# A change to a kernel

A Trainium2 kernel in raw Bass. Each change is traced through the code before it is run; then its result is given, and at the end why.

## The inputs

The reference program's inputs, by name, type and shape:

~~~text
L0_attn_x: float32 [4, 512, 512]
L0_attn_wq_a: float32 [128, 512]
L0_attn_q_a_ln_w: float32 [128]
L0_attn_wq_b: float32 [4096, 128]
L0_attn_wkv_a: float32 [96, 512]
L0_attn_kv_a_ln_w: float32 [32]
L0_attn_wkv_b: float32 [6144, 32]
L0_attn_wo: float32 [512, 4096]
L0_ffn_w_gate: float32 [1376, 512]
L0_ffn_w_up: float32 [1376, 512]
L0_ffn_w_down: float32 [512, 1376]
L0_c: float32 [4, 512]
L0_wmod: float32 [512, 3072]
~~~

## The kernel

This version passes the check below. Parts that the changes do not touch are left out, as marked.

~~~python
from contextlib import ExitStack
import concourse.bass as bass
from concourse import mybir
F32 = mybir.dt.float32
F32R = mybir.dt.float32r
I32 = mybir.dt.int32
BF16 = mybir.dt.bfloat16
ALU = mybir.AluOpType
ACT = mybir.ActivationFunctionType
AX = mybir.AxisListType
P = 128
B, S, D = 4, 512, 512
H, NOPE, ROPE, VD, KVR, QR = 32, 64, 64, 128, 32, 128
HALF = ROPE // 2
I = 1376
TC = S // P
KC = D // P
IC = (I + P - 1) // P
HG = 4
G = H // HG
QD = KVR + ROPE
QW = HG * QD
QA = QR + KVR + ROPE
TRI = P * TC * (TC + 1) // 2
ONE = 1
NEG = -3.0e38
EPS_LN, EPS_RMS, EPS_BIT = 1e-5, 1e-6, 1e-5
MSCALE = 0.1 * 4.852030263919617 + 1.0
SCALE = (NOPE + ROPE) ** -0.5 * MSCALE * MSCALE
SC_ORDER = [3, 2, 0, 1]
SC_BANK = {3: (0, 0), 2: (1, 0), 0: (1, 384), 1: (0, 0)}
P_OFF = {3: 0, 2: 512, 0: 896, 1: 1024}
T_OFF = {0: 0, 1: 512, 3: 896, 2: 1024}
PTS_COLS = {("act", False): (S, TRI), ("dve", False): (0, S), ("act", True): (0, 2 * S), ("dve", True): (2 * S, TRI)}
DVE_AFTER = {1: (0, 1), 2: (2, 3), 5: (4,), 6: (5,)}
OUT_AT = {1: [(0, [0])], 2: [(0, [1])], 3: [(0, [2])], 4: [(0, [3])], 5: [(0, [4, 5]), (1, [0])],
          6: [(0, [6]), (1, [1, 2])], 7: [(1, [3, 4])]}
OUT_BANK = (7, 5, 0, 1)
ROW_BANK = (4, 5, 2, 3)
def rows_of(ic):
    return min(P, I - ic * P)
def adaln_block(nc, x, wa, wqn, wkn, wqp, wv, wo, wg, wu, wd, qln, kvln, cT, wmod, cos, sin2, out, mod_dram):
    top = [(nc.sbuf_base + 31) // 32 * 32]
    def place(name, shape, dt=F32, at=None):
        size = 2 if dt is BF16 else 4
        for n in shape[1:]:
            size *= n
        off = top[0] if at is None else at
        t = nc.alloc_sbuf_tensor_at(name, list(shape), dt, offset=off)
        end = (off + size + 31) // 32 * 32
        assert end <= nc.sbuf_usable_end, name
        if at is None:
            top[0] = end
        return t, end
    ident, _ = place("ident", (P, P))
    ones, _ = place("ones", (P, P))
    mask, _ = place("mask", (P, S))
    cos_sb, _ = place("cos_sb", (P, TC, HALF))
    sin_sb, _ = place("sin_sb", (P, TC, 2, HALF))
    junk, e = place("junk", (P, IC * D // 4 // 2), at=top[0])
    below, _ = place("below", (P, 2, KC * I // 4), at=e)
    g_sb, _ = place("g_sb", (P, G, D))
    wq_sb, _ = place("wq_sb", (P, G * QW))
    wa_sb, _ = place("wa_sb", (P, KC, QA))
    kvln_sb, _ = place("kvln_sb", (P, KVR))
    qln_sb, _ = place("qln_sb", (P, 1))
    gate_raw, _ = place("gate_raw", (P, KC, I), at=top[0])
    gate_w, _ = place("gate_w", (P, KC, I), F32R)
    up_raw, _ = place("up_raw", (P, KC, I), at=top[0])
    up_w, _ = place("up_w", (P, KC, I), F32R)
    down_raw, _ = place("down_raw", (P, IC, D), at=top[0])
    down_w, _ = place("down_w", (P, IC, D), F32R)
    bit, _ = place("bit", (P, 32))
    mod_all, _ = place("mod_all", (P, 4, KC, B))
    x_sb, _ = place("x_sb", (P, TC, D))
    wqn_t, _ = place("wqn_t", (NOPE, H, QR), at=top[0])
    ut_sb, _ = place("ut_sb", (P, TC, 2 * D))
    wkn_t, _ = place("wkn_t", (NOPE, H, KVR), at=top[0])
    ga_sb, _ = place("ga_sb", (P, D))
    gb_sb, _ = place("gb_sb", (P, D))
    mod_a, _ = place("mod_a", (P, 2, KC))
    mod_c, _ = place("mod_c", (P, 2, KC))
    qnT, _ = place("qnT", (P, S))
    kt_sb, _ = place("kt_sb", (P, TC, QD))
    k_hi, _ = place("k_hi", (P, S), F32R)
    k_lo, _ = place("k_lo", (P, S), F32R)
    small_a, _ = place("small_a", (P, 96))
    small_c, _ = place("small_c", (P, 96))
    shared = top[0]
    q_hi, e = place("q_hi", (P, 2, S), F32R, at=shared)
    q_lo, e = place("q_lo", (P, 2, S), F32R, at=e)
    rot, e = place("rot", (P, 2, 2, 2, HG, HALF), at=e)
    rb, e = place("rb", (P, 2, TC, HG, KVR), at=e)
    pr, e = place("pr", (P, 2, TRI), at=e)
    pts, e = place("pts", (P, HG, TRI), at=e)
    rsb, e = place("rsb", (P, S), at=e)
    qs, e = place("qs", (P, 2, TC, HG, QD), at=e)
    stat, e = place("stat", (P, 64), at=e)
    wo_g, e = place("wo_g", (P, HG, D), at=e)
    wv_g, e = place("wv_g", (P, HG, KVR), at=e)
    below_p, e = place("below_p", (P, IC * D // H), BF16, at=e)
    xn, e = place("xn", (P, TC, D), at=shared)
    h2, e = place("h2", (P, KC, S), at=e)
    xn_a, hT = xn, h2
    stage, _ = place("stage", (P, 2, KC, 2 * D), at=e)
    h2_hi, e = place("h2_hi", (P, KC, S), F32R, at=e)
    h2_lo, e = place("h2_lo", (P, KC, S), F32R, at=e)
    gcopy, e = place("gcopy", (P, 2, S), at=e)
    inter, e = place("inter", (P, 2, S), at=e)
    i_hi, e = place("i_hi", (P, 2, S), F32R, at=e)
# ... lines 111 to 113 left out
    scr, e = place("scr", (P, TC, QR), at=e)
    krot, e = place("krot", (P, 2, TC, 2, HALF), at=e)
    mrow, _ = place("mrow", (B, 6, D), at=e)
    c_t, ce_t, cs_t = small_c[:, 0:16], small_c[:, 16:32], small_c[:, 32:48]
    ctx = ExitStack()
    ps = ctx.enter_context(nc.psum_tensor("ps", [P, 8, 512], F32))
    def sem(name):
        return ctx.enter_context(nc.semaphore(name))
    su_w = [sem(f"su_w{i}") for i in range(3)]
    su_stage = [sem(f"su_stage{i}") for i in range(2)]
    su_const = sem("su_const")
    su_c = sem("su_c")
    su_qk = sem("su_qk")
    su_wqp = sem("su_wqp")
    su_wa = sem("su_wa")
    su_id = sem("su_id")
    su_exp = sem("su_exp")
    su_silu = sem("su_silu")
    su_modps = sem("su_modps")
    su_modsb = sem("su_modsb")
    su_gate = sem("su_gate")
    su_gst = sem("su_gst")
    su_mt = sem("su_mt")
    su_wqps = sem("su_wqps")
    su_wqsb = sem("su_wqsb")
    gw_in = sem("gw_in")
    gw_used = sem("gw_used")
    g_done = sem("g_done")
    below_done = sem("below_done")
    tern_done = sem("tern_done")
    su_sum = sem("su_sum")
    su_sumps = sem("su_sumps")
    su_bit = sem("su_bit")
    su_tern = sem("su_tern")
    su_pad = sem("su_pad")
    su_modall = sem("su_modall")
    waits_passed = sem("waits_passed")
    x_in = sem("x_in")
    ga_in = sem("ga_in")
# ... lines 153 to 205 left out
    from_one = [x2_done, y_done, yp_done, y_out, s_done, av_done, pts_act, pts_dve, rsb_done, qg_abs, qg_rot, qh_done,
                ql_done, s_red, ut_done, q_tr, in_done, gw_used, g_done, below_done, tern_done]
    def alone(eng):
        eng.sem_inc(waits_passed, 1)
    x_v = x.rearrange("b (t p) d -> b p t d", p=P)
    out_v = out.rearrange("b (t p) d -> b p t d", p=P)
    N_CHAIN_A, N_CHAIN_C = 50, 48
    def rsqrt(dve, link, linked, y, v, a, t, eps):
        link(dve.tensor_scalar(a, v, eps, None, ALU.add))
        linked()
        link(dve.tensor_scalar(t.bitcast(I32), a.bitcast(I32), 1, None, ALU.logical_shift_right))
# ... lines 217 to 219 left out
        for _ in range(3):
# ... lines 221 to 226 left out
    def linker(eng, chain, base):
        n = [0]
        def link(ins):
            n[0] += 1
            ins.then_inc(chain, 1)
        def linked():
            eng.wait_ge(chain, base + n[0])
        return n, link, linked
    def pe_rows(pe, bb, half, pair):
        pe.wait_ge(xa_done, (bb + 1) * TC)
        for k in range(2 * half, 2 * half + 2):
            for t in range(TC):
                m = pe.transpose(ps[:, pair + k % 2, t * P:(t + 1) * P], xn_a[:, t, k * P:(k + 1) * P], ident[:])
            m.then_inc(tra_done, 1)
    def pe_latents(pe, bb, pair):
        pe.wait_ge(hT_done, (bb + 1) * KC)
        for t in range(TC):
            for k in range(KC):
                m = pe.matmul(ps[:, pair + t // 2, (t % 2) * 256:(t % 2) * 256 + QA], hT[:, k, t * P:(t + 1) * P],
                              wa_sb[:, k, :], start=(k == 0), stop=(k == KC - 1))
        m.then_inc(qa_ps, 1)
    def pe_latents_t(pe, bb, pair):
        pe.wait_ge(tok_done, (bb + 1) * 2)
        for t in range(TC):
            m = pe.transpose(ps[:, pair, t * P:(t + 1) * P], qtok[:, t, :], ident[:])
        m.then_inc(lat_tr, 1)
        for t in range(TC):
            m = pe.transpose(ps[0:QD, pair + 1, t * P:(t + 1) * P], kt_sb[:, t, :], ident[:])
        m.then_inc(lat_tr, 1)
    def act_rows(act, bb, half, pair):
        if half == 0:
            act.wait_ge(moda_done, bb + 1)
        for k in range(2 * half, 2 * half + 2):
            act.wait_ge(tra_done, bb * KC + k + 1)
            act.activation(hT[:, k, :], ps[:, pair + k % 2, :], ACT.Identity, bias=mod_a[:, 0, k:k + 1],
                           scale=mod_a[:, 1, k:k + 1]).then_inc(hT_done, 1)
    def act_latents(act, bb, pair):
        act.wait_ge(qa_ps, bb + 1)
        act.activation(qa_sb[:].rearrange("p (a t) n -> p a t n", a=2),
                       ps[:, pair:pair + 2, :].rearrange("p a (t n) -> p a t n", t=2)[:, :, :, 0:QA],
                       ACT.Copy).then_inc(qa_done, 1)
    def act_latents_t(act, bb, pair):
        act.wait_ge(lat_tr, bb * 2 + 1)
        act.activation(qnT[:], ps[:, pair, :], ACT.Copy, scale=qln_sb[:, 0:1]).then_inc(qnT_done, 1)
        act.wait_ge(lat_tr, bb * 2 + 2)
        act.activation(k_hi[0:QD, :], ps[0:QD, pair + 1, :], ACT.Copy).then_inc(kh_done, 1)
    def dve_projections(dve, bb):
        n, link, linked = linker(dve, chain_a, bb * N_CHAIN_A)
        mv = small_a[:, 24:32].rearrange("p (t e) -> p t e", e=2)
        def modulation():
            dve.tensor_copy(mod_a[:], mod_all[:, 0:2, :, bb]).then_inc(moda_done, 1)
        def statistics():
            dve.wait_ge(x_in, (bb + 1) * 16)
            for t in range(TC):
                link(dve.bn_stats(small_a[:, 6 * t:6 * t + 6], x_sb[:, t, :]))
        def root():
            linked()
            alone(dve)
            for t in range(TC):
                link(dve.bn_aggr(small_a[:, 24 + 2 * t:26 + 2 * t], small_a[:, 6 * t:6 * t + 6]))
            linked()
            rsqrt(dve, link, linked, small_a[:, 32:36], mv[:, :, 1], small_a[:, 64:68], small_a[:, 72:76], EPS_LN)
        def rows():
            for t in range(TC):
                dve.tensor_scalar(xn_a[:, t, :], x_sb[:, t, :], small_a[:, 24 + 2 * t:25 + 2 * t],
                                  small_a[:, 32 + t:33 + t], ALU.subtract, ALU.mult).then_inc(xa_done, 1)
        def norms():
            dve.wait_ge(qa_done, bb + 1)
            for t in range(TC):
                link(dve.tensor_tensor_reduce(scr[:, t, :], qa_sb[:, t, 0:QR], qa_sb[:, t, 0:QR], 1.0 / QR, 0.0,
                                              ALU.mult, ALU.add, small_a[:, 40 + t:41 + t]))
                link(dve.tensor_tensor_reduce(krot[:, 0, t, 0, :], qa_sb[:, t, QR:QR + KVR],
                                              qa_sb[:, t, QR:QR + KVR], 1.0 / KVR, 0.0,
                                              ALU.mult, ALU.add, small_a[:, 44 + t:45 + t]))
            linked()
            rsqrt(dve, link, linked, small_a[:, 48:56], small_a[:, 40:48], small_a[:, 64:72], small_a[:, 72:80],
                  EPS_RMS)
        def latents():
            for t in range(TC):
                link(dve.tensor_scalar(qtok[:, t, :], qa_sb[:, t, 0:QR], small_a[:, 48 + t:49 + t], None, ALU.mult))
                link(dve.scalar_tensor_tensor(kt_sb[:, t, 0:KVR], qa_sb[:, t, QR:QR + KVR],
                                              small_a[:, 52 + t:53 + t], kvln_sb[:], ALU.mult, ALU.mult))
            xk = qa_sb[:, :, QR + KVR:QA].rearrange("p t (e j) -> p t e j", e=2)
            link(dve.tensor_tensor(krot[:, 0], xk, cos_sb[:].unsqueeze(2).broadcast_to((P, TC, 2, HALF)), ALU.mult))
            link(dve.tensor_tensor(krot[:, 1], xk, sin_sb[:], ALU.mult))
            linked()
            dve.tensor_tensor(kt_sb[:, :, KVR:KVR + HALF], krot[:, 0, :, 0], krot[:, 1, :, 1],
                              ALU.add).then_inc(tok_done, 1)
            dve.tensor_tensor(kt_sb[:, :, KVR + HALF:QD], krot[:, 0, :, 1], krot[:, 1, :, 0],
                              ALU.add).then_inc(tok_done, 1)
            assert n[0] == N_CHAIN_A, n[0]
        return [modulation, statistics, root, rows, norms, latents]
    def dve_key_low(dve, bb, pair):
        dve.wait_ge(kh_done, bb + 1)
        dve.tensor_tensor(k_lo[0:QD, :], ps[0:QD, pair + 1, :], k_hi[0:QD, :].bitcast(F32),
                          ALU.subtract).then_inc(kl_done, 1)
    with nc.Block() as block:
        @block.sync
        def _(sp):
            for s_ in from_one:
                sp.sem_inc(s_, ONE)
            sp.dma_start(c_t, cT).then_inc(su_c, 16)
            wmod_v = wmod.rearrange("(k p) n -> p k n", p=P)
            sp.dma_start(stage[:, 0], wmod_v[:, :, 0:1024]).then_inc(su_stage[0], 16)
            sp.dma_start(x_sb[:], x_v[0]).then_inc(x_in, 16)
            sp.dma_start(stage[:, 1], wmod_v[:, :, 1024:2048]).then_inc(su_stage[1], 16)
            sp.wait_ge(su_modps, 2)
            sp.dma_start(stage[:, 0], wmod_v[:, :, 2048:3072]).then_inc(su_stage[0], 16)
            sp.dma_start(gate_raw[:], wg.rearrange("(k p) n -> p k n", p=P)).then_inc(su_w[0], 16)
            sp.dma_start(wqn_t[:], wqn).then_inc(su_qk, 16)
            sp.dma_start(wkn_t[:], wkn).then_inc(su_qk, 16)
            sp.dma_start(wa_sb[:], wa.rearrange("(k p) n -> p k n", p=P)).then_inc(su_wa, 16)
            sp.dma_start(cos_sb[:], cos.rearrange("(t p) j -> p t j", p=P)).then_inc(su_const, 16)
            sp.dma_start(sin_sb[:], sin2.rearrange("(t p) e j -> p t e j", p=P)).then_inc(su_const, 16)
            sp.dma_start(qln_sb[:], qln).then_inc(su_const, 16)
            sp.dma_start(kvln_sb[:], kvln.partition_broadcast(P)).then_inc(su_const, 16)
            sp.dma_start(up_raw[:], wu.rearrange("(k p) n -> p k n", p=P)).then_inc(su_w[1], 16)
            sp.dma_start(wq_sb[:].rearrange("p (g a n) -> p g a n", g=G, a=3)[:, :, 1:3, :], wqp).then_inc(su_wqp, 16)
            sp.wait_ge(su_pad, 1)
            sp.dma_start(down_raw[:, 0:IC - 1, :],
                         wd[0:(IC - 1) * P, :].rearrange("(k p) n -> p k n", p=P)).then_inc(su_w[2], 16)
            sp.dma_start(down_raw[0:rows_of(IC - 1), IC - 1, :], wd[(IC - 1) * P:, :]).then_inc(su_w[2], 16)
            sp.wait_ge(su_gate, 4)
            sp.dma_start(mod_dram, mrow[:]).then_inc(su_gst, 16)
            sp.wait_ge(su_gst, 16)
            sp.wait_ge(su_wqp, 16)
            sp.wait_ge(su_wqps, 2)
            sp.dma_start(ga_sb[:], mod_dram[0, 2 * D:3 * D].partition_broadcast(P)).then_inc(ga_in, 16)
            sp.dma_start(gb_sb[:], mod_dram[0, 5 * D:6 * D].partition_broadcast(P)).then_inc(gb_in, 16)
        @block.gpsimd
        def _(pool):
            pool.memset(ident[:], 0.0).then_inc(su_id, 1)
            pool.memset(ones[:], 1.0).then_inc(su_id, 1)
            pool.memset(mask[:], 0.0).then_inc(su_id, 1)
            pool.memset(down_raw[:, IC - 1, :], 0.0).then_inc(su_pad, 1)
            pool.wait_ge(su_id, 3)
            pool.affine_select(out=ident[:], in_=ident[:], compare_op=ALU.not_equal, fill=1.0, base=0,
                               pattern=[[-1, P]], channel_multiplier=1).then_inc(su_id, 1)
            pool.affine_select(out=mask[:], in_=mask[:], compare_op=ALU.is_ge, fill=NEG, base=S - P,
                               pattern=[[-1, S]], channel_multiplier=1).then_inc(su_id, 1)
        @block.scalar
        def _(act):
            act.wait_ge(su_c, 16)
            act.activation(ce_t, c_t, ACT.Exp, scale=-1.0).then_inc(su_exp, 1)
            def sums(n, raw, need):
                act.wait_ge(su_w[n], need)
                flat = raw[:].rearrange("p a b -> p (a b)")
                q = flat.shape[1] // 4
                for i in range(4):
                    if 4 * n + i >= 1:
                        act.wait_ge(su_sum, 4 * n + i)
                    act.activation(junk[:].bitcast(BF16)[:, 0:q], flat[:, i * q:(i + 1) * q], ACT.Abs,
                                   accum_out=bit[:, 4 * n + i:4 * n + i + 1]).then_inc(su_sum, 1)
            def queries(i):
                act.wait_ge(su_wqps, i + 1)
                act.activation(wq_sb[:].rearrange("p (g a n) -> p g a n", g=G, a=3)[:, 4 * i:4 * i + 4, 0, :],
                               ps[:, 3 - i, :].rearrange("p (g n) -> p g n", g=4), ACT.Copy).then_inc(su_wqsb, 1)
            sums(0, gate_raw, 16)
            act_rows(act, 0, 0, 4)
            act_rows(act, 0, 1, 6)
            act_latents(act, 0, 4)
            queries(0)
            sums(1, up_raw, 16)
            act.wait_ge(su_const, 64)
            act_latents_t(act, 0, 6)
            sums(2, down_raw, 32)
            queries(1)
        @block.tensor
        def _(pe):
            def modulation(i):
                pe.wait_ge(su_stage[i % 2], 16 * (i // 2 + 1))
                for n in range(2):
                    if 2 * i + n >= 2:
                        pe.wait_ge(su_modsb, 2 * i + n - 1)
                    for k in range(KC):
                        m = pe.matmul(ps[0:B, n, :], cs_t[:, k * B:(k + 1) * B], stage[:, i % 2, k, n * D:(n + 1) * D],
                                      start=(k == 0), stop=(k == KC - 1))
                    m.then_inc(su_modps, 1)
            def weight_sum(n):
                pe.wait_ge(su_sum, 4 * n + 4)
                pe.matmul(ps[:, 0, n * 4:n * 4 + 4], ones[:], bit[:, 4 * n:4 * n + 4], start=True,
                          stop=True).then_inc(su_sumps, 1)
            pe.wait_ge(su_silu, 3)
            modulation(0)
            modulation(1)
            pe.wait_ge(su_id, 5)
            pe_rows(pe, 0, 0, 4)
            pe_rows(pe, 0, 1, 6)
            modulation(2)
            pe.wait_ge(su_modsb, 6)
            for n, a in enumerate((0, 1, 3, 4)):
                for k in range(KC):
                    i = (n * KC + k) * B
                    m = pe.transpose(ps[:, 2, i:i + B], mrow[:, a, k * P:(k + 1) * P], ident[0:B, 0:B])
            m.then_inc(su_mt, 1)
            def queries(i):
                for h in range(i * H // 4, (i + 1) * H // 4):
                    m = pe.matmul(ps[:, 3 - h // 16, (h % 16) * KVR:(h % 16 + 1) * KVR], wqn_t[:, h, :],
                                  wkn_t[:, h, :], start=True, stop=True)
                if i % 2 == 1:
                    m.then_inc(su_wqps, 1)
            pe.wait_ge(su_qk, 32)
            queries(0)
            weight_sum(0)
            pe.wait_ge(su_wa, 16)
            pe_latents(pe, 0, 4)
            queries(1)
            pe.wait_ge(su_modall, 1)
            queries(2)
            pe_latents_t(pe, 0, 6)
            queries(3)
            for n in (1, 2):
                pe.wait_ge(su_bit, 5 * n - 4)
                weight_sum(n)
        @block.vector
        def _(dve):
            dve.wait_ge(su_exp, 1)
            dve.tensor_scalar(ce_t, ce_t, 1.0, None, ALU.add).then_inc(su_silu, 1)
            dve.wait_ge(su_silu, 1)
            dve.reciprocal(cs_t, ce_t).then_inc(su_silu, 1)
            dve.wait_ge(su_silu, 2)
            dve.tensor_tensor(cs_t, cs_t, c_t, ALU.mult).then_inc(su_silu, 1)
            def modulation(i):
                dve.wait_ge(su_modps, i + 1)
                dve.tensor_copy(mrow[:, i, :], ps[0:B, i % 2, :]).then_inc(su_modsb, 1)
            def thresholds(n):
                dve.wait_ge(su_sumps, n + 1)
                dve.tensor_reduce(bit[:, 12 + n:13 + n], ps[:, 0, n * 4:n * 4 + 4], AX.X, ALU.add).then_inc(su_bit, 1)
                dve.wait_ge(su_bit, n * 5 + 1)
                dve.tensor_scalar(bit[:, 15 + n:16 + n], bit[:, 12 + n:13 + n], 1.0 / (I * D), None,
                                  ALU.mult).then_inc(su_bit, 1)
                dve.wait_ge(su_bit, n * 5 + 2)
                dve.tensor_scalar(bit[:, 18 + n:19 + n], bit[:, 15 + n:16 + n], EPS_BIT, 0.5, ALU.add,
                                  ALU.mult).then_inc(su_bit, 1)
                if n == 0:
                    dve.tensor_copy(bit[:, 24:25], bit[:, 15:16]).then_inc(su_bit, 1)
                else:
                    dve.tensor_tensor(bit[:, 24 + n:25 + n], bit[:, 23 + n:24 + n], bit[:, 15 + n:16 + n],
                                      ALU.mult).then_inc(su_bit, 1)
                dve.wait_ge(su_bit, n * 5 + 3)
                dve.tensor_scalar(bit[:, 21 + n:22 + n], bit[:, 18 + n:19 + n], -1.0, None, ALU.mult).then_inc(su_bit, 1)
            def ternary(n, raw, w):
                rf, wf = (a[:].rearrange("p a b -> p (a b)") for a in (raw, w))
                q = rf.shape[1] // 4
                for i in range(4):
                    sl = slice(i * q, (i + 1) * q)
                    done = (4 * n + i) * 2
                    if done >= 4:
                        dve.wait_ge(su_tern, done - 2)
                    dve.tensor_scalar(below[:, i % 2, :], rf[:, sl], bit[:, 21 + n:22 + n], None,
                                      ALU.is_lt).then_inc(su_tern, 1)
                    dve.wait_ge(su_tern, done + 1)
                    dve.scalar_tensor_tensor(wf[:, sl], rf[:, sl], bit[:, 18 + n:19 + n], below[:, i % 2, :],
                                             ALU.is_gt, ALU.subtract).then_inc(su_tern, 1)
            shifts, statistics, root, rows, norms, latents = dve_projections(dve, 0)
            statistics()
            root()
            rows()
            for i in range(6):
                modulation(i)
            dve.wait_ge(su_mt, 1)
            dve.tensor_copy(mod_all[:].rearrange("p a k b -> p (a k b)"), ps[:, 2, 0:4 * KC * B]).then_inc(su_modall, 1)
            dve.wait_ge(su_modall, 1)
            scales = mod_all[:].rearrange("p (e f) k b -> p e f (k b)", f=2)[:, :, 1, :]
            dve.tensor_scalar(scales, scales, 1.0, None, ALU.add).then_inc(su_modall, 1)
            dve.wait_ge(su_modall, 2)
            shifts()
            gates = mrow[:].rearrange("b (e f) n -> b e f n", e=2)[:, :, 2, :]
            size = mrow[:].rearrange("b (e f) n -> b e f n", e=2)[:, :, 0, :]
            dve.scalar_tensor_tensor(size, gates, -1.0, gates, ALU.mult, ALU.max).then_inc(su_gate, 1)
            dve.wait_ge(su_gate, 1)
            dve.tensor_scalar(gates, gates, 0.0, 2.0, ALU.is_ge, ALU.mult).then_inc(su_gate, 1)
            dve.wait_ge(su_gate, 2)
            dve.tensor_scalar(gates, gates, -1.0, None, ALU.add).then_inc(su_gate, 1)
            dve.wait_ge(su_gate, 3)
            dve.scalar_tensor_tensor(gates, size, 0.25, gates, ALU.max, ALU.mult).then_inc(su_gate, 1)
            thresholds(0)
            dve.wait_ge(su_bit, 5)
            ternary(0, gate_raw, gate_w)
            norms()
            dve.wait_ge(su_const, 64)
            latents()
            dve_key_low(dve, 0, 6)
            thresholds(1)
            dve.wait_ge(su_bit, 10)
            ternary(1, up_raw, up_w)
            thresholds(2)
            dve.wait_ge(su_bit, 15)
            dve.wait_ge(su_tern, 16)
    def low(eng, b, t):
        eng.wait_ge(h2hi_done, b * TC + t + 1)
        cols = slice(t * P, (t + 1) * P)
        eng.tensor_tensor(h2_lo[:, :, cols], h2[:, :, cols], h2_hi[:, :, cols].bitcast(F32),
                          ALU.subtract).then_inc(h2lo_done, 1)
    def steps(eng, b, step):
        with eng.Fori(0, H // 8 - 1) as it:
            for j in range(8):
                step(b * H + it * 8, b * G + it * 2, it * 2, j, False)
        it = H // 8 - 1
        for j in range(8):
            step(b * H + it * 8, b * G + it * 2, it * 2, j, True)
    def batches(eng, batch):
        batch(0, True, True)
        with eng.Fori(1, B - 1) as b:
            batch(b, True, False)
        batch(B - 1, False, False)
    START = [("Q", 0), ("Q", 1), ("Q", 2), ("X", 0), ("Q", 3), ("S", 0)]
    def ffn_order(with_next):
        if not with_next:
            return [("F", ic) for ic in range(IC)]
        return [("F", 0), ("F", 1), ("F", 2), ("F", 3), ("R", 0), ("R", 1), ("F", 4), ("L", 0), ("F", 5), ("F", 6),
                ("F", 7), ("T", 0), ("F", 8), ("Q", 0), ("Q", 1), ("F", 9), ("X", 0), ("Q", 2), ("F", 10), ("Q", 3),
                ("S", 0)]
    def parts_of(i):
        return range(2 * i, min(2 * i + 2, 7))
    with nc.Block() as block:
        @block.sync
        def _(sp):
            def batch(b, with_next, first):
                if first:
                    with sp.Fori(0, G) as g:
                        sp.wait_ge(gw_used, ONE + g)
                        alone(sp)
                        sp.dma_start(wo_g[:], wo[:, bass.ds(g * HG, HG), :]).then_inc(gw_in, 16)
                        sp.dma_start(wv_g[:], wv[:, bass.ds(g * HG, HG), :]).then_inc(gw_in, 16)
                if with_next:
                    sp.wait_ge(x2_done, ONE + (b + 1) * TC)
                    alone(sp)
                    sp.dma_start(x_sb[:], x_v[b + 1]).then_inc(x_in, 16)
                    sp.dma_start(ga_sb[:], mod_dram[b + 1, 2 * D:3 * D].partition_broadcast(P)).then_inc(ga_in, 16)
                for t in range(TC):
                    sp.wait_ge(y_done, ONE + b * TC + t + 1)
                    alone(sp)
                    sp.dma_start(out_v[b, :, t, :], ut_sb[:, t, 0:D]).then_inc(y_out, 16)
                if with_next:
                    sp.dma_start(gb_sb[:], mod_dram[b + 1, 5 * D:6 * D].partition_broadcast(P)).then_inc(gb_in, 16)
            batches(sp, batch)
            sp.wait_ge(y_out, ONE + B * 16 * TC)
        @block.gpsimd
        def _(pool):
            def rotate(pb, p, G_par, tc, first):
                pool.wait_ge(qg_rot, ONE + (pb + p + 1) * 2)
                if not first:
                    pool.wait_ge(q_tr, ONE + pb + 4 * (p // 4 - 1))
                r = rot[:, p % 2]
                o = qs[:, G_par, tc]
                pool.tensor_tensor(o[:, :, KVR:KVR + HALF], r[:, 0, 0], r[:, 1, 1], ALU.add).then_inc(qs_done, 1)
                pool.tensor_tensor(o[:, :, KVR + HALF:QD], r[:, 0, 1], r[:, 1, 0], ALU.add).then_inc(qs_done, 1)
            def batch(b, with_next, first):
                def step(ub, gb, gl, j, last):
                    pool.wait_ge(rs_done, ub + j + 1)
                    alone(pool)
                    pool.tensor_copy(rb[:, j // 4, :, j % 4, :],
                                     stat[:, 32 + 4 * (j % 4):36 + 4 * (j % 4)].unsqueeze(2).broadcast_to((P, TC, KVR))
                                     ).then_inc(rb_done, 1)
                    p = j + 7
                    if not (last and p >= 8):
                        rotate(ub, p, (p // 4) % 2, p % 4, False)
                steps(pool, b, step)
                for t in range(3):
                    low(pool, b, t)
                if with_next:
                    for p in range(7):
                        rotate((b + 1) * H, p, p // 4, p % 4, p < 4)
                for t in range(TC):
                    pool.wait_ge(yp_done, ONE + b * TC + t + 1)
                    pool.tensor_tensor(ut_sb[:, t, 0:D], ut_sb[:, t, D:2 * D], ut_sb[:, t, 0:D],
                                       ALU.add).then_inc(y_done, 1)
            for p in range(7):
                rotate(0, p, p // 4, p % 4, p < 4)
            batches(pool, batch)
        @block.scalar
        def _(act):
            def q_abs(ub, p, first, bank=7):
                act.wait_ge(qg_rot, ONE + (ub + p + 1) * 2)
                if not first:
                    act.wait_ge(q_tr, ONE + ub + 4 * (p // 4 - 1))
                act.activation(qs[:, (p // 4) % 2, p % 4, :, 0:KVR],
                               ps[:, bank, 0:HG * KVR].rearrange("p (h c) -> p h c", h=HG), ACT.Copy).then_inc(qg_abs, 1)
            def q_high(ub, v, bank=5):
                act.wait_ge(q_tr, ONE + ub + v + 1)
                if v >= 1:
                    act.wait_ge(s_done, ONE + (ub + v - 1) * 4)
                act.activation(q_hi[0:QD, v % 2, :], ps[0:QD, bank, :], ACT.Copy).then_inc(qh_done, 1)
# ... lines 611 to 618 left out
            def batch(b, with_next, first):
# ... lines 620 to 651 left out
                for n, (kind, ic) in enumerate(ffn_order(with_next)):
# ... lines 653 to 656 left out
                    M = rows_of(ic)
                    act.wait_ge(gate_ps, b * IC + ic + 1)
                    if ic >= 2:
                        act.wait_ge(in_done, ONE + b * IC + ic - 1)
                    act.activation(gcopy[0:M, ic % 2, :], ps[0:M, pair, :], ACT.Copy).then_inc(gc_done, 1)
                    act.wait_ge(in_done, ONE + b * IC + ic + 1)
                    if ic >= 2:
                        act.wait_ge(dn_used, b * (IC - 1) + ic - 1)
                    act.activation(i_hi[0:M, ic % 2, :], inter[0:M, ic % 2, :], ACT.Copy).then_inc(ihi_done, 1)
            def piece(bb, kind, i, pair):
                if kind == "R":
                    act_rows(act, bb, i, pair)
                elif kind == "L":
                    act_latents(act, bb, pair)
                elif kind == "T":
                    act_latents_t(act, bb, pair)
                elif kind == "Q":
                    for p in parts_of(i):
                        q_abs(bb * H, p, p < 4, pair + p % 2)
                elif kind == "X":
                    for v in range(2):
                        q_high(bb * H, v, pair + v)
# ... lines 679 to 682 left out
        def _(pe):
            def q_gen(ub, p, gl, bank=None):
                if bank is None:
                    bank = 7
                    pe.wait_ge(qg_abs, ONE + ub + p)
                    pe.wait_ge(qg_rot, ONE + (ub + p) * 2)
                tc = p % 4
                w = wq_sb[:, bass.ds((gl + p // 4) * QW, QW)]
                pe.matmul(ps[:, bank, 0:QW], qnT[:, tc * P:(tc + 1) * P], w, start=True,
                          stop=True).then_inc(qg_done, 1)
            def q_transpose(ub, v, bank=None):
                pe.wait_ge(qs_done, (ub + 4 * (v // 4) + 4) * 2)
                pe.wait_ge(qg_abs, ONE + ub + 4 * (v // 4) + 4)
# ... lines 696 to 702 left out
            def scores(ub, w, chunks, base=0, again=True):
# ... lines 704 to 710 left out
                for qc in chunks:
# ... lines 712 to 717 left out
                    pe.matmul(o, q_lo[0:QD, w % 2, q], k_hi[0:QD, 0:n], start=False, stop=True).then_inc(s_done, 1)
            def piece(bb, kind, i, pair):
                if kind == "R":
                    pe_rows(pe, bb, i, pair)
                elif kind == "L":
                    pe_latents(pe, bb, pair)
                elif kind == "T":
                    pe_latents_t(pe, bb, pair)
                elif kind == "Q":
                    if i == 0:
                        pe.wait_ge(qnT_done, bb + 1)
                    for p in parts_of(i):
                        q_gen(bb * H, p, 0, pair + p % 2)
                elif kind == "X":
                    for v in range(2):
                        q_transpose(bb * H, v, pair + v)
                elif kind == "S":
                    pe.wait_ge(kh_done, bb + 1)
                    pe.wait_ge(kl_done, bb + 1)
                    scores(bb * H, 0, SC_ORDER[:3], pair)
            def free(bb, kind, i):
                if kind == "F":
                    pe.wait_ge(in_done, ONE + (bb - 1) * IC + i + 1)
                elif kind == "R":
                    pe.wait_ge(hT_done, bb * KC + 2 * i + 2)
                elif kind == "L":
                    pe.wait_ge(qa_done, bb + 1)
# ... lines 745 to 752 left out
            def batch(b, with_next, first):
                scores(b * H, 0, SC_ORDER[3:], 4)
                pe.wait_ge(in_done, ONE + b * IC)
                pe.wait_ge(qg_abs, ONE + b * H + 7)
                scores(b * H, 1, SC_ORDER[:3], 6)
# ... lines 758 to 764 left out
                def out_rows(t, gs):
                    for g in gs:
                        m = pe.matmul(ps[:, OUT_BANK[t], :], ut_sb[:, t, g * P:(g + 1) * P], g_sb[:, g, :],
                                      start=(g == 0), stop=(g == G - 1))
                    if G - 1 in gs:
                        m.then_inc(op_done, 1)
# ... lines 771 to 833 left out
                def rows_t(t):
                    pe.wait_ge(xc_done, b * TC + t + 1)
                    for k in range(KC):
                        m = pe.transpose(ps[:, ROW_BANK[t], k * P:(k + 1) * P], xn[:, t, k * P:(k + 1) * P], ident[:])
                    m.then_inc(trc_done, 1)
# ... lines 839 to 849 left out
                def gate_up(ic, pair, cols):
                    M = rows_of(ic)
                    for w, bank, s_ in ((gate_w, pair, gate_ps), (up_w, pair + 1, up_ps)):
                        for k in range(KC):
                            for i, a in enumerate((h2_hi, h2_lo)):
                                m = pe.matmul(ps[0:M, bank, cols], w[:, k, ic * P:ic * P + M], a[:, k, cols],
                                              start=(k == 0 and i == 0), stop=(k == KC - 1 and i == 1))
                        if cols.stop == S:
                            m.then_inc(s_, 1)
# ... lines 859 to 866 left out
                def down(ic):
                    M = rows_of(ic)
                    pe.wait_ge(ihi_done, b * IC + ic + 1)
                    pe.wait_ge(ilo_done, b * IC + ic + 1)
                    for t in range(TC):
                        for n, w in enumerate((i_hi, i_lo)):
                            m = pe.matmul(ps[:, t, :], w[0:M, ic % 2, t * P:(t + 1) * P], down_w[0:M, ic, :],
                                          start=(ic == 0 and n == 0), stop=(ic == IC - 1 and n == 1))
                        if ic == IC - 1:
                            m.then_inc(dn_done, 1)
                    if ic < IC - 1:
                        m.then_inc(dn_used, 1)
                order = ffn_order(with_next)
                for n, (kind, ic) in enumerate(order):
                    pair = 4 + 2 * (n % 2)
                    if n >= 2:
                        free(b + 1, *order[n - 2])
                    if kind == "S":
                        continue
                    if kind != "F":
                        piece(b + 1, kind, ic, pair)
                        continue
                    gate_up(ic, pair, slice(S // 2 if ic < 2 else 0, S))
                    if ic >= 1:
                        down(ic - 1)
                if with_next:
                    piece(b + 1, "S", 0, pair)
                down(IC - 1)
            for n, (kind, i) in enumerate(START):
                if n >= 2:
                    free(0, *START[n - 2])
                piece(0, kind, i, 6 - 2 * (n % 2))
            batches(pe, batch)
        @block.vector
        def _(dve):
# ... lines 902 to 913 left out
            def q_low(ub, v, bank=5):
                dve.wait_ge(qh_done, ONE + ub + v + 1)
                dve.tensor_tensor(q_lo[0:QD, v % 2, :], ps[0:QD, bank, :], q_hi[0:QD, v % 2, :].bitcast(F32),
                                  ALU.subtract).then_inc(ql_done, 1)
            def maxes(ub, w, base=0, last_at=None):
                if w >= 2:
                    dve.wait_ge(pt_done, ub + w - 1)
                for i, qc in enumerate(SC_ORDER):
# ... lines 922 to 925 left out
                    bank += base
                    if i == 3 and last_at is not None:
                        bank, off = last_at
                    n = (qc + 1) * P
# ... lines 930 to 935 left out
                dve.tensor_scalar(stat[:, 8 + 4 * (w % 2):12 + 4 * (w % 2)], stat[:, 4 * (w % 2):4 + 4 * (w % 2)],
                                  -SCALE, None, ALU.mult).then_inc(negm, 1)
            def batch(b, with_next, first):
                maxes(b * H, 1, 6, (0, 0))
                q_low(b * H, 2)
                def step(ub, gb, gl, j, last):
# ... lines 942 to 948 left out
                    dve.wait_ge(av_done, ONE + gb + g)
                    lo, hi = PTS_COLS["dve", first]
                    dve.tensor_copy(pts[:, j % 4, lo:hi],
                                    ps[:, 2:5, :].rearrange("p a n -> p (a n)")[:, lo:hi]).then_inc(pts_dve, 1)
                    if not (last and j + 7 >= 8):
                        q_rot(ub, j + 7)
                    if not (last and j + 2 >= 8):
                        maxes(ub, j + 2)
                    if not (last and j + 3 >= 8):
                        q_low(ub, j + 3)
                    if j % 4 == 3:
                        dve.wait_ge(y_out, ONE + b * (16 * TC))
                        dve.wait_ge(av_done, ONE + gb + g + 1)
                        dve.wait_ge(rsb_done, ONE + gb + g + 1)
                        dve.tensor_tensor(ut_sb[:, :, bass.ds((gl + g) * P, P)],
                                          ps[:, 6, :].rearrange("p (t n) -> p t n", t=TC),
                                          rsb[:].rearrange("p (t n) -> p t n", t=TC), ALU.mult).then_inc(ut_done, 1)
                    if first:
                        u, q = ub + j, IC * D // H
                        raw, w = (a[:].rearrange("p a b -> p (a b)")[:, bass.ds(u * q, q)] for a in (down_raw, down_w))
                        dve.wait_ge(tern_done, ONE + u)
                        dve.tensor_scalar(below_p[:], raw, bit[:, 23:24], None, ALU.is_lt).then_inc(below_done, 1)
                        dve.wait_ge(below_done, ONE + u + 1)
                        dve.scalar_tensor_tensor(w, raw, bit[:, 20:21], below_p[:], ALU.is_gt,
                                                 ALU.subtract).then_inc(tern_done, 1)
                steps(dve, b, step)
                n_c, link, linked = linker(dve, chain_c, b * N_CHAIN_C)
                dve.tensor_copy(mod_c[:], mod_all[:, 2:4, :, b]).then_inc(modc_done, 1)
                dve.wait_ge(ga_in, (b + 1) * 16)
                for ts in ((0, 1), (2,), (3,)):
                    w = len(ts)
                    for t in ts:
                        dve.wait_ge(op_done, b * TC + t + 1)
# ... lines 982 to 997 left out
                    for i, t in enumerate(ts):
                        dve.tensor_scalar(xn[:, t, :], ut_sb[:, t, 0:D], small_c[:, 12 + 2 * i:13 + 2 * i],
                                          small_c[:, 16 + i:17 + i], ALU.subtract, ALU.mult).then_inc(xc_done, 1)
                dve.wait_ge(h2lo_done, b * TC + 3)
                low(dve, b, 3)
                pieces = dve_projections(dve, b + 1) if with_next else []
                for n, (kind, ic) in enumerate(ffn_order(with_next)):
                    pair = 4 + 2 * (n % 2)
                    if kind == "S":
                        continue
                    if kind != "F":
                        piece(b + 1, kind, ic, pair)
                        continue
                    M = rows_of(ic)
                    dve.wait_ge(gc_done, b * IC + ic + 1)
                    dve.wait_ge(up_ps, b * IC + ic + 1)
                    if ic >= 2:
                        dve.wait_ge(ihi_done, b * IC + ic - 1)
                        dve.wait_ge(ilo_done, b * IC + ic - 1)
                    dve.tensor_tensor(inter[0:M, ic % 2, :], ps[0:M, pair + 1, :], gcopy[0:M, ic % 2, :],
                                      ALU.mult).then_inc(in_done, 1)
                    dve.wait_ge(ihi_done, b * IC + ic + 1)
                    if ic >= 2:
                        dve.wait_ge(dn_used, b * (IC - 1) + ic - 1)
                    dve.tensor_tensor(i_lo[0:M, ic % 2, :], inter[0:M, ic % 2, :], i_hi[0:M, ic % 2, :].bitcast(F32),
                                      ALU.subtract).then_inc(ilo_done, 1)
                    if with_next and ic in DVE_AFTER:
                        for i in DVE_AFTER[ic]:
                            pieces[i]()
                if with_next:
                    piece(b + 1, "S", 0, pair)
                dve.wait_ge(gb_in, (b + 1) * 16)
                for t in range(TC):
                    dve.wait_ge(dn_done, b * TC + t + 1)
                    dve.scalar_tensor_tensor(ut_sb[:, t, D:2 * D], ps[:, t, :], bit[:, 26:27], gb_sb[:], ALU.mult,
                                             ALU.mult).then_inc(yp_done, 1)
                assert n_c[0] == N_CHAIN_C, n_c[0]
            def piece(bb, kind, i, pair):
                if kind == "T":
                    dve_key_low(dve, bb, pair)
                elif kind == "Q":
                    for p in parts_of(i):
                        q_rot(bb * H, p, pair + p % 2)
                elif kind == "X":
                    for v in range(2):
                        q_low(bb * H, v, pair + v)
                elif kind == "S":
                    maxes(bb * H, 0, pair)
            for n, (kind, i) in enumerate(START):
                piece(0, kind, i, 6 - 2 * (n % 2))
            batches(dve, batch)
    ctx.close()
def rope_tables():
# ... lines 1051 to 1053 left out
    def corr_dim(r):
        return ROPE * math.log(orig / (r * 2 * math.pi)) / (2 * math.log(base))
    low = max(math.floor(corr_dim(32.0)), 0)
    high = min(math.ceil(corr_dim(1.0)), ROPE - 1)
    hi = high + 0.001 if low == high else float(high)
    ramp = np.clip((np.arange(HALF, dtype=np.float32) - low) / (hi - low), 0.0, 1.0)
    inv_freq_mask = 1.0 - ramp
# ... lines 1061 to 1065 left out
def kernel(L0_attn_x, L0_attn_wq_a, L0_attn_q_a_ln_w, L0_attn_wq_b, L0_attn_wkv_a, L0_attn_kv_a_ln_w, L0_attn_wkv_b,
# ... lines 1067 to 1077 left out
    arrays = {
# ... lines 1079 to 1089 left out
        "kvln": con(L0_attn_kv_a_ln_w),
        "cT": con(np.asarray(L0_c).T.reshape(KC, P, B).transpose(1, 0, 2).reshape(P, KC * B)),
        "wmod": con(L0_wmod),
        "cos": cos,
# ... lines 1094 to 1096 left out
    aps = {n: nc.dram_tensor(n, a.shape, F32, kind="ExternalInput").ap() for n, a in arrays.items()}
    out = nc.dram_tensor("out", (B, S, D), F32, kind="ExternalOutput").ap()
    mod_dram = nc.dram_tensor("mod_dram", (B, 6 * D), F32, kind="Internal").ap()
# ... lines 1100 to 1103 left out
~~~

## The check

Each version is built for the chip and then run in the instruction-level simulator with its race detector on. The run must end, and the outputs must be finite and agree with the reference within bounds. A version can fail by a data race, a semaphore race, a deadlock, NaN or inf, wrong values, a read of memory that it has not written, or a refusal by the build. The simulator fills memory that was never written with NaN and refuses most reads of bytes that still belong to an earlier tile.

## Change 1, to the kernel above

~~~diff
--- before.py
+++ after.py
@@ -36,6 +36,7 @@
 OUT_AT = {1: [(0, [0])], 2: [(0, [1])], 3: [(0, [2])], 4: [(0, [3])], 5: [(0, [4, 5]), (1, [0])],
           6: [(0, [6]), (1, [1, 2])], 7: [(1, [3, 4])]}
 OUT_BANK = (7, 5, 0, 1)
+UP_AHEAD = 3
 ROW_BANK = (4, 5, 2, 3)
 def rows_of(ic):
     return min(P, I - ic * P)
@@ -68,6 +69,7 @@
     gate_w, _ = place("gate_w", (P, KC, I), F32R)
     up_raw, _ = place("up_raw", (P, KC, I), at=top[0])
     up_w, _ = place("up_w", (P, KC, I), F32R)
+    stage_c, _ = place("stage_c", (P, KC, 2 * D), at=top[0])
     down_raw, _ = place("down_raw", (P, IC, D), at=top[0])
     down_w, _ = place("down_w", (P, IC, D), F32R)
     bit, _ = place("bit", (P, 32))
@@ -98,7 +100,7 @@
     stat, e = place("stat", (P, 64), at=e)
     wo_g, e = place("wo_g", (P, HG, D), at=e)
     wv_g, e = place("wv_g", (P, HG, KVR), at=e)
-    below_p, e = place("below_p", (P, IC * D // H), BF16, at=e)
+    below_p, e = place("below_p", (P, S), BF16, at=e)
     xn, e = place("xn", (P, TC, D), at=shared)
     h2, e = place("h2", (P, KC, S), at=e)
     xn_a, hT = xn, h2
@@ -120,7 +122,7 @@
     def sem(name):
         return ctx.enter_context(nc.semaphore(name))
     su_w = [sem(f"su_w{i}") for i in range(3)]
-    su_stage = [sem(f"su_stage{i}") for i in range(2)]
+    su_stage = [sem(f"su_stage{i}") for i in range(4)]
     su_const = sem("su_const")
     su_c = sem("su_c")
     su_qk = sem("su_qk")
@@ -140,6 +142,8 @@
     gw_used = sem("gw_used")
     g_done = sem("g_done")
     below_done = sem("below_done")
+    up_below = sem("up_below")
+    up_tern = sem("up_tern")
     tern_done = sem("tern_done")
     su_sum = sem("su_sum")
     su_sumps = sem("su_sumps")
@@ -320,6 +324,15 @@
         dve.wait_ge(kh_done, bb + 1)
         dve.tensor_tensor(k_lo[0:QD, :], ps[0:QD, pair + 1, :], k_hi[0:QD, :].bitcast(F32),
                           ALU.subtract).then_inc(kl_done, 1)
+    def ternary_up(dve, ic, under):
+        M = rows_of(ic)
+        raw, w = (a[:, :, ic * P:ic * P + M] for a in (up_raw, up_w))
+        under = under[:, 0:KC * M].rearrange("p (k m) -> p k m", k=KC)
+        if ic >= 1:
+            dve.wait_ge(up_tern, ic)
+        dve.tensor_scalar(under, raw, bit[:, 22:23], None, ALU.is_lt).then_inc(up_below, 1)
+        dve.wait_ge(up_below, ic + 1)
+        dve.scalar_tensor_tensor(w, raw, bit[:, 19:20], under, ALU.is_gt, ALU.subtract).then_inc(up_tern, 1)
     with nc.Block() as block:
         @block.sync
         def _(sp):
@@ -327,11 +340,11 @@
                 sp.sem_inc(s_, ONE)
             sp.dma_start(c_t, cT).then_inc(su_c, 16)
             wmod_v = wmod.rearrange("(k p) n -> p k n", p=P)
-            sp.dma_start(stage[:, 0], wmod_v[:, :, 0:1024]).then_inc(su_stage[0], 16)
+            sp.dma_start(stage[:, 0, :, 0:D], wmod_v[:, :, 0:D]).then_inc(su_stage[0], 16)
+            sp.dma_start(stage[:, 0, :, D:2 * D], wmod_v[:, :, D:2 * D]).then_inc(su_stage[1], 16)
+            sp.dma_start(stage[:, 1], wmod_v[:, :, 2 * D:4 * D]).then_inc(su_stage[2], 16)
             sp.dma_start(x_sb[:], x_v[0]).then_inc(x_in, 16)
-            sp.dma_start(stage[:, 1], wmod_v[:, :, 1024:2048]).then_inc(su_stage[1], 16)
-            sp.wait_ge(su_modps, 2)
-            sp.dma_start(stage[:, 0], wmod_v[:, :, 2048:3072]).then_inc(su_stage[0], 16)
+            sp.dma_start(stage_c[:], wmod_v[:, :, 4 * D:6 * D]).then_inc(su_stage[3], 16)
             sp.dma_start(gate_raw[:], wg.rearrange("(k p) n -> p k n", p=P)).then_inc(su_w[0], 16)
             sp.dma_start(wqn_t[:], wqn).then_inc(su_qk, 16)
             sp.dma_start(wkn_t[:], wkn).then_inc(su_qk, 16)
@@ -342,6 +355,7 @@
             sp.dma_start(kvln_sb[:], kvln.partition_broadcast(P)).then_inc(su_const, 16)
             sp.dma_start(up_raw[:], wu.rearrange("(k p) n -> p k n", p=P)).then_inc(su_w[1], 16)
             sp.dma_start(wq_sb[:].rearrange("p (g a n) -> p g a n", g=G, a=3)[:, :, 1:3, :], wqp).then_inc(su_wqp, 16)
+            sp.wait_ge(su_modps, 6)
             sp.wait_ge(su_pad, 1)
             sp.dma_start(down_raw[:, 0:IC - 1, :],
                          wd[0:(IC - 1) * P, :].rearrange("(k p) n -> p k n", p=P)).then_inc(su_w[2], 16)
@@ -394,12 +408,14 @@
         @block.tensor
         def _(pe):
             def modulation(i):
-                pe.wait_ge(su_stage[i % 2], 16 * (i // 2 + 1))
+                piece = stage_c[:] if i == 2 else stage[:, i]
                 for n in range(2):
+                    if i == 0 or n == 0:
+                        pe.wait_ge(su_stage[n if i == 0 else i + 1], 16)
                     if 2 * i + n >= 2:
                         pe.wait_ge(su_modsb, 2 * i + n - 1)
                     for k in range(KC):
-                        m = pe.matmul(ps[0:B, n, :], cs_t[:, k * B:(k + 1) * B], stage[:, i % 2, k, n * D:(n + 1) * D],
+                        m = pe.matmul(ps[0:B, n, :], cs_t[:, k * B:(k + 1) * B], piece[:, k, n * D:(n + 1) * D],
                                       start=(k == 0), stop=(k == KC - 1))
                     m.then_inc(su_modps, 1)
             def weight_sum(n):
@@ -409,10 +425,10 @@
             pe.wait_ge(su_silu, 3)
             modulation(0)
             modulation(1)
+            modulation(2)
             pe.wait_ge(su_id, 5)
             pe_rows(pe, 0, 0, 4)
             pe_rows(pe, 0, 1, 6)
-            modulation(2)
             pe.wait_ge(su_modsb, 6)
             for n, a in enumerate((0, 1, 3, 4)):
                 for k in range(KC):
@@ -465,24 +481,25 @@
                                       ALU.mult).then_inc(su_bit, 1)
                 dve.wait_ge(su_bit, n * 5 + 3)
                 dve.tensor_scalar(bit[:, 21 + n:22 + n], bit[:, 18 + n:19 + n], -1.0, None, ALU.mult).then_inc(su_bit, 1)
-            def ternary(n, raw, w):
-                rf, wf = (a[:].rearrange("p a b -> p (a b)") for a in (raw, w))
+            def ternary_gate():
+                rf, wf = (a[:].rearrange("p a b -> p (a b)") for a in (gate_raw, gate_w))
                 q = rf.shape[1] // 4
                 for i in range(4):
                     sl = slice(i * q, (i + 1) * q)
-                    done = (4 * n + i) * 2
-                    if done >= 4:
-                        dve.wait_ge(su_tern, done - 2)
-                    dve.tensor_scalar(below[:, i % 2, :], rf[:, sl], bit[:, 21 + n:22 + n], None,
-                                      ALU.is_lt).then_inc(su_tern, 1)
-                    dve.wait_ge(su_tern, done + 1)
-                    dve.scalar_tensor_tensor(wf[:, sl], rf[:, sl], bit[:, 18 + n:19 + n], below[:, i % 2, :],
+                    if i >= 2:
+                        dve.wait_ge(su_tern, 2 * i - 2)
+                    dve.tensor_scalar(below[:, i % 2, :], rf[:, sl], bit[:, 21:22], None, ALU.is_lt).then_inc(su_tern, 1)
+                    dve.wait_ge(su_tern, 2 * i + 1)
+                    dve.scalar_tensor_tensor(wf[:, sl], rf[:, sl], bit[:, 18:19], below[:, i % 2, :],
                                              ALU.is_gt, ALU.subtract).then_inc(su_tern, 1)
             shifts, statistics, root, rows, norms, latents = dve_projections(dve, 0)
-            statistics()
-            root()
+            for i in range(4):
+                modulation(i)
+                if i == 1:
+                    statistics()
+                    root()
             rows()
-            for i in range(6):
+            for i in range(4, 6):
                 modulation(i)
             dve.wait_ge(su_mt, 1)
             dve.tensor_copy(mod_all[:].rearrange("p a k b -> p (a k b)"), ps[:, 2, 0:4 * KC * B]).then_inc(su_modall, 1)
@@ -502,17 +519,19 @@
             dve.scalar_tensor_tensor(gates, size, 0.25, gates, ALU.max, ALU.mult).then_inc(su_gate, 1)
             thresholds(0)
             dve.wait_ge(su_bit, 5)
-            ternary(0, gate_raw, gate_w)
+            ternary_gate()
             norms()
             dve.wait_ge(su_const, 64)
             latents()
             dve_key_low(dve, 0, 6)
             thresholds(1)
             dve.wait_ge(su_bit, 10)
-            ternary(1, up_raw, up_w)
+            dve.wait_ge(su_tern, 8)
+            for ic in range(UP_AHEAD):
+                ternary_up(dve, ic, below[:, 0])
             thresholds(2)
             dve.wait_ge(su_bit, 15)
-            dve.wait_ge(su_tern, 16)
+            dve.wait_ge(up_tern, UP_AHEAD)
     def low(eng, b, t):
         eng.wait_ge(h2hi_done, b * TC + t + 1)
         cols = slice(t * P, (t + 1) * P)
@@ -886,6 +905,8 @@
                     if kind != "F":
                         piece(b + 1, kind, ic, pair)
                         continue
+                    if first and ic >= UP_AHEAD:
+                        pe.wait_ge(up_tern, ic + 1)
                     gate_up(ic, pair, slice(S // 2 if ic < 2 else 0, S))
                     if ic >= 1:
                         down(ic - 1)
@@ -967,9 +988,9 @@
                         u, q = ub + j, IC * D // H
                         raw, w = (a[:].rearrange("p a b -> p (a b)")[:, bass.ds(u * q, q)] for a in (down_raw, down_w))
                         dve.wait_ge(tern_done, ONE + u)
-                        dve.tensor_scalar(below_p[:], raw, bit[:, 23:24], None, ALU.is_lt).then_inc(below_done, 1)
+                        dve.tensor_scalar(below_p[:, 0:q], raw, bit[:, 23:24], None, ALU.is_lt).then_inc(below_done, 1)
                         dve.wait_ge(below_done, ONE + u + 1)
-                        dve.scalar_tensor_tensor(w, raw, bit[:, 20:21], below_p[:], ALU.is_gt,
+                        dve.scalar_tensor_tensor(w, raw, bit[:, 20:21], below_p[:, 0:q], ALU.is_gt,
                                                  ALU.subtract).then_inc(tern_done, 1)
                 steps(dve, b, step)
                 n_c, link, linked = linker(dve, chain_c, b * N_CHAIN_C)
@@ -1021,6 +1042,8 @@
                         dve.wait_ge(dn_used, b * (IC - 1) + ic - 1)
                     dve.tensor_tensor(i_lo[0:M, ic % 2, :], inter[0:M, ic % 2, :], i_hi[0:M, ic % 2, :].bitcast(F32),
                                       ALU.subtract).then_inc(ilo_done, 1)
+                    if first and ic + UP_AHEAD < IC:
+                        ternary_up(dve, ic + UP_AHEAD, below_p)
                     if with_next and ic in DVE_AFTER:
                         for i in DVE_AFTER[ic]:
                             pieces[i]()
~~~

### Trace

1. Hunks in order:
   - `UP_AHEAD = 3` is new.
   - `stage_c` (P, 4, 1024) is placed at down_raw's address.
   - `below_p` grows from 176 to 512 bf16.
   - `su_stage` goes from 2 to 4 semaphores. `up_below` and `up_tern` are new and start at 0 (not in `from_one`).
   - `ternary_up` is a helper over column chunks of `up_raw`/`up_w`.
   - SP: wmod arrives in four DMAs. The `su_modps` 2 wait goes, and a `su_modps` 6 wait stands before the down_raw DMAs.
   - PE: `modulation` picks its piece and semaphore, and `modulation(2)` moves ahead of `pe_rows`.
   - DVE block 1: `ternary` becomes `ternary_gate`, the modulation copies interleave with statistics, and three up chunks are converted.
   - PE block 2 waits on `up_tern`. The DVE down ternary slices `below_p`, and the FFN loop converts chunk ic+3.

2. Space, in bytes per partition, because `below_p` ends the overlay.
   - Constants: 512+512+2048+512+1024 = 4608.
   - g_sb 16384 → 20992; wq 12288 → 33280; wa 3584 → 36864; kvln 128, qln 32 → 37024.
   - gate 22016 → 59040; up 22016 → 81056; down 22528 → 103584.
   - bit 128, mod_all 256 → 103968; x 8192 → 112160; ut 16384 → 128544; ga+gb 4096 → 132640; mod_a/c 64 → 132704.
   - qnT 2048, kt 1536, k_hi/k_lo 4096 → 140384; small 768 → 141152 = shared.
   - Overlay: q_hi, q_lo 8192; rot 12288; rb 16384; pr 26624; pts 47104; rsb 49152; qs 61440; stat 61696; wo_g 69888; wv_g 70400; below_p 71424.
   - The end is 212576. With 224−16 KiB = 212992 usable, 416 bytes remain above a base of zero. The base is not printed, so this is tight but fits on the shown numbers.

3. Does the larger `below_p` (70400..71424), now live in the FFN, hit an FFN buffer? xn 8192, h2 16384, h2_hi 24576, h2_lo 32768, gcopy 36864, inter 40960, i_hi 45056. The three left-out lines then hold i_lo, qa_sb and qtok by their use (about 4096+3584+2048 → 54784). scr → 56832 and krot → 58880 follow. Only mrow, 58880..71168, reaches `below_p`, and mrow is used only in block 1. Its DMA read is closed by `sp.wait_ge(su_gst, 16)`.

4. `stage_c` takes 16384 bytes at 81056, which covers down_raw chunks 0..7.
   - Pool's memset writes chunk 10 (offset 20480), so the bytes are disjoint.
   - The down DMA overwrites chunks 0..7 after `sp.wait_ge(su_modps, 6)`. The sixth increment is on the last matmul that reads `stage_c`, and PE had waited for su_stage[3] before reading. Both hazards close there.

5. Stage semaphores.
   - i=0: n=0 waits su_stage[0], n=1 waits su_stage[1]. i=1 waits [2] and i=2 waits [3], each for 16.
   - One DMA feeds each semaphore, so no count mixes.
   - The removed `su_modps` 2 wait protected only the reuse of stage[:, 0], and that reuse is gone. gate_raw, wqn_t, wkn_t and the rest of the list do not share stage's bytes (shared+16384..49152).

6. Can the new order deadlock?
   - PE bank writes 0 and 1 are free. Write 2 needs modsb 1, write 3 needs 2, write 4 needs 3, write 5 needs 4.
   - DVE copies 0 and 1, does statistics and root (x_in 16, whose DMA is issued without any wait), copies 2 and 3, then `rows()`, then 4 and 5.
   - Copies 2 and 3 need modps 3 and 4, which need only modsb 1 and 2. Writes 4 and 5 need copies 2 and 3. `pe_rows` needs xa_done 4, from `rows()`, which depends on PE only up to modps 4. There is no cycle.
   - Banks: write 4 goes to bank 0 after copy 2. DVE may then read bank 1 for copy 3, and write 5 to bank 1 waits for modsb 4. No bank is shared at one time.

7. `ternary_gate`: increments run to 8. i=2 waits 2 and i=3 waits 4, so `below[:, i % 2]` is free; the wait on 2i+1 covers the mask. Then `dve.wait_ge(su_tern, 8)` precedes the reuse of `below[:, 0]`.

8. Up chunks in block 1. Bit columns 22 and 19 come from thresholds(1), and `su_bit` 10 covers all five increments of n=1.
   - ACT's sums over up_raw precede: PE waited su_sum 8, then sumps 2 reached DVE.
   - `under` is 512 of the 1376 floats. ic=0,1,2 wait up_tern 1 and 2 before rewriting it.
   - `up_tern` 3 is awaited before the block ends, so g_sb, which lies over `below`, is not touched by a pending access.

9. Operands: raw, w and under are all (P, 4, M) in SBUF; M=128 gives 512 elements, and the last chunk, M=96, gives 384. In `below_p` 512 bf16 suffice. The values 0 and 1 are exact in bf16. raw and w share the same addresses element by element, so no half overwrites another's unread source. All partitions start at 0, and the dtypes are legal for VectorE.

10. Block 2, who needs which chunk? gate_up for 0, 1, 2 uses the block 1 chunks.
   - At ic=3 PE waits up_tern 4, given by ternary_up(3), after DVE's F0. At ic=6 it waits 7, after F3. At ic=10 it waits 11, after F7 (7+3<11). F8..F10 add none.
   - Every chunk 3..10 is converted once, before its reader.

11. Is there a cycle there? DVE F(ic−3) needs gate_ps/up_ps of ic−3, gc, ihi, and dn_used for ic−4 at most. PE issued all of these before its F(ic) wait, since it runs down(ic−2) during F(ic−1).
   - Pieces: norms after F5 need qa_done, from L, which PE issues before F5. latents run after F6, and T comes after F7 on PE. ternary_up is placed before the pieces, so it adds no dependence on them. This closes.

12. First FFN use of `below_p` against the last down conversion: the last `scalar_tensor_tensor` reads it at u=31 (tern_done 33), and the printed DVE lines wait only to ONE+31.
   - Is ternary_up(3) ordered after it? Later DVE instructions increment xc_done, and DVE then waits `h2lo_done` b*TC+3, which comes through PE, ACT and Pool from those increments.
   - The Trainium skill gives VectorE a strict FIFO queue, and the thresholds code already counts several DVE increments on one semaphore. A later instruction's completion therefore stands behind the earlier read. It is ordered.

13. DVE writes up_w columns of chunk ic+3 while PE may read chunk ic+1 or ic+2. These columns are disjoint within each k. The same style already exists: `low` writes h2_lo columns beside reads of other columns. Chunk ic+3 itself is read only behind the wait.

14. `first` is true only for `batch(0, True, True)`, outside the Fori, so the absolute values of `up_tern` and `up_below` are never repeated. Four extra semaphores are few against the 256 on the core, of which some are reserved, though the full total is not printed.

15. Weighing: the riskiest access is the in-place conversion of up_w chunk ic+3 beside running matmuls, closed by `pe.wait_ge(up_tern, ic + 1)`. The next risk is the `below_p` growth, leaving about 416 bytes. No fault was found, and the forecast is that the version passes.

Verdict before the run: it passes the check (chance of passing: 85 in 100).

### Result

The version passed the check.

## Why change 1 passed

A near version failed with a data race:

~~~text
RaceCondition: Single-core race (core 0)
WRITE(below_p_95) without proper synchronization with prior op READ(mrow_109) that updates su_gst to 16, but this WRITE only waited on su_gst >= 0. The prior op is SDMA packets on HWDGE queue of SP (qSPDynamicHW) engines 0,1,2,3 (#18 on engine 0).
Prior Instruction I-155 :  SP DMACopy wait:S[su_gate]>=4 out=[dt.float32@mod_dram_set:[[3072, 4], [1, 3072]]] in=[dt.float32@mrow_109_set:[[3072, 4], [1, 3072]]] queue=qSPDynamicHW mode=Copy oob_is_err=True cce_op=AluOpType.bypass single_packet=False ant_dge_precooked=True  update:S[su_gst]+=16
[cut]
~~~

From that version to this one:

~~~diff
--- before.py
+++ after.py
@@ -325,13 +325,13 @@
         dve.tensor_tensor(k_lo[0:QD, :], ps[0:QD, pair + 1, :], k_hi[0:QD, :].bitcast(F32),
                           ALU.subtract).then_inc(kl_done, 1)
-    def ternary_up(dve, ic):
+    def ternary_up(dve, ic, under):
         M = rows_of(ic)
         raw, w = (a[:, :, ic * P:ic * P + M] for a in (up_raw, up_w))
-        below_u = below_p[:, 0:KC * M].rearrange("p (k m) -> p k m", k=KC)
+        under = under[:, 0:KC * M].rearrange("p (k m) -> p k m", k=KC)
         if ic >= 1:
             dve.wait_ge(up_tern, ic)
-        dve.tensor_scalar(below_u, raw, bit[:, 22:23], None, ALU.is_lt).then_inc(up_below, 1)
+        dve.tensor_scalar(under, raw, bit[:, 22:23], None, ALU.is_lt).then_inc(up_below, 1)
         dve.wait_ge(up_below, ic + 1)
-        dve.scalar_tensor_tensor(w, raw, bit[:, 19:20], below_u, ALU.is_gt, ALU.subtract).then_inc(up_tern, 1)
+        dve.scalar_tensor_tensor(w, raw, bit[:, 19:20], under, ALU.is_gt, ALU.subtract).then_inc(up_tern, 1)
     with nc.Block() as block:
         @block.sync
@@ -527,9 +527,9 @@
             thresholds(1)
             dve.wait_ge(su_bit, 10)
+            dve.wait_ge(su_tern, 8)
             for ic in range(UP_AHEAD):
-                ternary_up(dve, ic)
+                ternary_up(dve, ic, below[:, 0])
             thresholds(2)
             dve.wait_ge(su_bit, 15)
-            dve.wait_ge(su_tern, 8)
             dve.wait_ge(up_tern, UP_AHEAD)
     def low(eng, b, t):
@@ -1044,5 +1044,5 @@
                                       ALU.subtract).then_inc(ilo_done, 1)
                     if first and ic + UP_AHEAD < IC:
-                        ternary_up(dve, ic + UP_AHEAD)
+                        ternary_up(dve, ic + UP_AHEAD, below_p)
                     if with_next and ic in DVE_AFTER:
                         for i in DVE_AFTER[ic]:
~~~

The easiest break is scratch memory for the first three up chunks. `below_p` starts 70400 bytes into the overlay and now ends at 71424. `mrow` covers 58880..71168, so they share 768 bytes, inside row 5 of `mrow`. SP sends `mrow` to `mod_dram` after `su_gate` 4, and DVE never waits on `su_gst`. The near version wrote `below_p[:, 0:KC * M]` in the first block. Its message names that pair: a WRITE of `below_p` that waited only for `su_gst` >= 0 against the SP DMACopy's READ of `mrow`. The writer's own line is cut; it is likely the `tensor_scalar` of `ternary_up`.

Here `ternary_up(dve, ic, below[:, 0])` uses scratch inside the `g_sb` area, which the DMA does not touch. The moved `dve.wait_ge(su_tern, 8)` ends the gate pass's use of it first. `below_p` is written only in the second block, after SP has passed `sp.wait_ge(su_gst, 16)` and the first block has ended. The deciding rule, from the message, is that an engine's write over bytes a DMA reads must be ordered after that DMA's completion. The Trainium skill agrees that only the full count of 16 shows a DMA finished.

On a chip. No chip run of this version is shown, and a pass in the simulator leaves that open.

The trace in hindsight. The forecast was right. Steps 3 and 7 decide it together: step 3 finds that `mrow` reaches `below_p` and names the `su_gst` wait, and step 7 shows the first block using `below[:, 0]` behind `su_tern` 8. Step 3 leaves unsaid that DVE does not wait on `su_gst`, so the block boundary carries SP's wait to it. Recounted: overlay end 71424, total 212576, 416 bytes spare above base zero; `mrow` ended at 212320 before. Step 3's layout rests partly on left-out placements, and step 12's chain through `h2lo_done` on left-out lines. The pass settles the space doubt of step 2 and the semaphore total of step 14 for the build. Step 15 ranks the in-place `up_w` conversion as riskiest, though the near run broke at the scratch.

To carry over. When a conversion is split across two blocks with scratch placed by hand offsets, check for each block which buffers share the scratch's bytes and whether the writing engine is ordered after any DMA still reading them. A wait on the issuing queue alone does not hold back another engine in the same block.
